# A change to a kernel

A Trainium2 kernel in raw Bass. Each change is traced through the code before it is run; then its result is given, and at the end why.

## The inputs

From the reference program:

~~~python
kernel_name = 'mk_seq_preln_d1_jaxref_r2_fc97ed'
_drawn_inputs = setup_inputs
def setup_inputs(seed: int=0):
    np.random.seed(seed)
    _w = jnp.asarray
    def _L0_attn_setup():
        import jax, jax.numpy as jnp
        import numpy as np
        EPS = 1e-08
        def unit_projection(x):
            f = jnp.fft.fft(x)
            f = f / (jnp.abs(f) + EPS)
            return jnp.fft.ifft(f).real
        def bind(a, b):
            return jnp.fft.ifft(jnp.fft.fft(a) * jnp.fft.fft(b)).real
        def unbind(s, a):
            return jnp.fft.ifft(jnp.fft.fft(s) * jnp.conj(jnp.fft.fft(a))).real
        key = jax.random.key(seed)
        B, S, D = (4, 2048, 512)
        ks = jax.random.split(key, 7)
        scale = 1.0 / np.sqrt(D)
        x = jax.random.normal(ks[0], (B, S, D), dtype=jnp.float32)
        Wq = jax.random.uniform(ks[1], (D, D), jnp.float32, -scale, scale)
        bq = jax.random.uniform(ks[2], (D,), jnp.float32, -scale, scale)
        Wk = jax.random.uniform(ks[3], (D, D), jnp.float32, -scale, scale)
        bk = jax.random.uniform(ks[4], (D,), jnp.float32, -scale, scale)
        Wv = jax.random.uniform(ks[5], (D, D), jnp.float32, -scale, scale)
        bv = jax.random.uniform(ks[6], (D,), jnp.float32, -scale, scale)
        return {'x': x, 'Wq': Wq, 'bq': bq, 'Wk': Wk, 'bk': bk, 'Wv': Wv, 'bv': bv}
    _L0_attn_in = _L0_attn_setup()
    def _L0_ffn_setup():
        import jax, jax.numpy as jnp
        import numpy as np
        DIM = 512
        DEPTH = 7
        PAR = 8
        N_NODES = 2 ** (DEPTH + 1) - 1
        WIDTH = PAR * N_NODES
        key = jax.random.key(seed)
        k1, k2, k3, k4 = jax.random.split(key, 4)
        init_k = float(np.sqrt(1.0 / DIM))
        init_k2 = float(np.sqrt(1.0 / ((DEPTH + 1) * PAR)))
        oldx = jax.random.normal(k1, (4, 1024, DIM), dtype=jnp.float32)
        W_in = jax.random.uniform(k2, (WIDTH, DIM), jnp.float32, -init_k, init_k)
        b_in = jax.random.uniform(k3, (WIDTH,), jnp.float32, -init_k, init_k)
        W_out = jax.random.uniform(k4, (DIM, WIDTH), jnp.float32, -init_k2, init_k2)
        return {'oldx': oldx, 'W_in': W_in, 'b_in': b_in, 'W_out': W_out}
    _L0_ffn_in = _L0_ffn_setup()
    _d = {'L0_attn_x': _L0_attn_in['x'], 'L0_attn_Wq': _L0_attn_in['Wq'], 'L0_attn_bq': _L0_attn_in['bq'], 'L0_attn_Wk': _L0_attn_in['Wk'], 'L0_attn_bk': _L0_attn_in['bk'], 'L0_attn_Wv': _L0_attn_in['Wv'], 'L0_attn_bv': _L0_attn_in['bv'], 'L0_ffn_W_in': _L0_ffn_in['W_in'], 'L0_ffn_b_in': _L0_ffn_in['b_in'], 'L0_ffn_W_out': _L0_ffn_in['W_out']}
    _x0 = _d['L0_attn_x']
    _d['L0_attn_x'] = jax.random.normal(jax.random.fold_in(jax.random.key(seed), 1), (2, 4096, 512), dtype=_x0.dtype)
    del _x0
    return _d
def setup_inputs(seed=0):
    import zlib
    import numpy as np
    out = dict(_drawn_inputs(seed))
    spreads = {}
    factors = {'L0_ffn_b_in': 5.354}
    for name, (base, spread) in spreads.items():
        noise = np.random.default_rng([zlib.crc32(name.encode()), seed]).standard_normal(out[name].shape)
        drawn = base * np.exp(spread * noise) if base else spread * noise
        out[name] = jnp.asarray(drawn.astype(out[name].dtype))
    for name, factor in factors.items():
        out[name] = (out[name] * factor).astype(out[name].dtype)
    return out
~~~

## The kernel

This version passes the check below. Parts that the changes do not touch are left out, as marked.

~~~python
from contextlib import ExitStack
import concourse.bass as bass
from concourse import mybir
P = 128
D = 512
KT = D // P
SEQ = 4096
TOK = 8192
T = 256
J = T // P
NB = TOK // T
SEQ_BLOCKS = SEQ // T
TREES = 8
NODES = 255
INNER = 127
WIDTH = TREES * 2 * P
HB = D // 2
NCOS = HB + 1
MIRRORED = list(range(NCOS)) + list(range(D - 1, NCOS - 1, -1))
ALU = mybir.AluOpType
ACT = mybir.ActivationFunctionType
F32 = mybir.dt.float32
F16 = mybir.dt.float16
I32 = mybir.dt.int32
AX_X = mybir.AxisListType.X
RMAX = bass.bass_isa.ReduceOp.max
X_SCALE = 2.0 ** 11
LN_EPS = 1e-5
UNIT_EPS = 1e-8
ONE_EXP = 1 << 23
TOP = 14
A_DOWN = 2.0 ** -10
TABLE_SCALE = 2.0 ** 14
IDFT_SCALE = 2.0 / D / TABLE_SCALE
Q, K, V, G_IN, G_OUT = range(5)
GROUPS = 5
SCALE_ORDER = (Q, G_IN, K, G_OUT, V)
TURN_Q, TURN_K, TURN_V, TURN_IN, TURN_OUT = (SCALE_ORDER.index(g) + 1 for g in (Q, K, V, G_IN, G_OUT))
PIECES = 4
PEEK_KEPT = 34
ARENA = 24064
class Pieces:
    count = 0
def build(nc, x, wq, wk, wv, b_qkv, w_in_t, b_in_t, w_out_t, dft, table_hi, table_lo, table_sp, ln_eps_d, ident_d, path_d,
          flags, keep_d, out):
    with ExitStack() as ctx:
        def sb(name, shape, dt=F32):
            return ctx.enter_context(nc.sbuf_tensor(name, shape, dt))
        def sem(name):
            return ctx.enter_context(nc.semaphore(name))
        wf_hi = sb("wf_hi", [P, 3, KT, D], F16)
        wf_lo = sb("wf_lo", [P, 3, KT, D], F16)
        win_mem = sb("win_mem", [P, KT * WIDTH])
        wout_mem = sb("wout_mem", [P, 2 * TREES * D])
        half = KT * WIDTH // 2
        win_hi = win_mem[:, 0:half].bitcast(F16).rearrange("p (k w) -> p k w", k=KT)
        win_lo = win_mem[:, half:].bitcast(F16).rearrange("p (k w) -> p k w", k=KT)
        wout_hi = wout_mem[:, 0:half].bitcast(F16).rearrange("p (m d) -> p m d", d=D)
# ... lines 59 to 64 left out
        flag = sb("flag", [P, 2])
        keep = sb("keep", [P, NB + 1])
        bias_f = sb("bias_f", [P, KT, 3])
        bias_im0 = sb("bias_im0", [P, 3])
        bias_in = sb("bias_in", [P, 2, TREES])
        thr = sb("thr", [P, TREES])
        eps_s = sb("eps_s", [P, 3])
        eps_sp = sb("eps_sp", [96, 1])
        ln_eps = sb("ln_eps", [P, 1])
        s_logit = sb("s_logit", [P, 1])
        s_act = sb("s_act", [P, 1])
        s_out = sb("s_out", [P, 1])
# ... lines 77 to 79 left out
        sc = sb("sc", [P, GROUPS])
        inv = sb("inv", [P, GROUPS])
        arena = sb("arena", [P, ARENA])
# ... lines 83 to 97 left out
        xr = take(J * D).rearrange("p (j d) -> p j d", j=J)
# ... lines 99 to 128 left out
        dft_s = ffn_mem[:, 0:2048].rearrange("p (k f) -> p k f", k=KT)
        wnat_s = ffn_mem[:, 2048:8192].rearrange("p (x k d) -> p x k d", x=3, k=KT)
        wout_s = ffn_mem
        peek_s = arena[:, 0:2 * TREES * D // 2]
        wf_s = arena[:, 4096:4096 + 3 * KT * D].rearrange("p (x k f) -> p x k f", x=3, k=KT)
        win_s = wout_mem[:, :]
        b_nat = sb("b_nat", [P, KT, 3])
        fb_s = sb("fb_s", [P, KT, 3])
        bank_a = [ctx.enter_context(nc.psum_tensor(f"bank_a{n}", [P, D], F32)) for n in range(3)]
        bank_b = [ctx.enter_context(nc.psum_tensor(f"bank_b{n}", [P, D], F32)) for n in range(2)]
        bank_c = [ctx.enter_context(nc.psum_tensor(f"bank_c{n}", [P, D], F32)) for n in range(3)]
        const_in = sem("const_in")
# ... lines 141 to 143 left out
        win_in = sem("win_in")
        peek_in = sem("peek_in")
        peek_abs = sem("peek_abs")
        wout_in = sem("wout_in")
        cleared = sem("cleared")
        fw_full = sem("fw_full")
        fw_copied = sem("fw_copied")
        fb_full = sem("fb_full")
        fb_copied = sem("fb_copied")
        scanned = sem("scanned")
        peak_kept = sem("peak_kept")
        grp_max = sem("grp_max")
        grp_all = sem("grp_all")
        grp_step = sem("grp_step")
        scaled = sem("scaled")
        consts_done = sem("consts_done")
        wf_hi_done = sem("wf_hi_done")
        wf_lo_done = sem("wf_lo_done")
# ... lines 162 to 224 left out
        def steps(eng, step):
            step(-1, False, True, True)
            step(0, True, True, True)
            with eng.Fori(1, NB - 2) as i:
                step(i, True, True, True)
            step(NB - 2, True, True, False)
            step(NB - 1, True, False, False)
        def chunks(flat):
            w = flat.shape[1] // PIECES
            return [flat[:, c * w:(c + 1) * w] for c in range(PIECES)]
        N_CONST = 7
        block = ctx.enter_context(nc.Block())
        @block.sync
        def _(sp):
            sp.dma_start(dft_s, dft.rearrange("(k p) f -> p k f", p=P)).then_inc(dft_in, 16)
            sp.dma_start(b_nat[:, :, :], b_qkv).then_inc(dft_in, 16)
            sp.dma_start(wnat_s[:, Q], wq.rearrange("(k p) d -> p k d", p=P)).then_inc(proj_in[Q], 16)
            sp.dma_start(ident[:, :], ident_d).then_inc(ident_in, 16)
            sp.dma_start(xa, x_v[0]).then_inc(x_loaded, 16)
            sp.dma_start(wnat_s[:, K], wk.rearrange("(k p) d -> p k d", p=P)).then_inc(proj_in[K], 16)
            sp.dma_start(wnat_s[:, V], wv.rearrange("(k p) d -> p k d", p=P)).then_inc(proj_in[V], 16)
            sp.dma_start(win_s.rearrange("p (k w) -> p k w", k=KT),
                         w_in_t.rearrange("(k p) w -> p k w", p=P)).then_inc(win_in, 16)
            sp.dma_start(bias_in[:, :, :], b_in_t.rearrange("p (c t) -> p c t", c=2)).then_inc(win_in, 16)
            sp.dma_start(path[:, :], path_d).then_inc(const_in, 16)
            sp.dma_start(flag[:, :], flags).then_inc(const_in, 16)
            sp.dma_start(keep[:, :], keep_d).then_inc(const_in, 16)
            sp.dma_start(tab_hi[:, :, :], table_hi.rearrange("(k p) n -> p k n", p=P)).then_inc(const_in, 16)
            sp.dma_start(tab_lo[:, :, :], table_lo.rearrange("(k p) n -> p k n", p=P)).then_inc(const_in, 16)
            sp.dma_start(tab_sp[:, :], table_sp).then_inc(const_in, 16)
            sp.dma_start(ln_eps[:, :], ln_eps_d).then_inc(const_in, 16)
            w_out_v = w_out_t.rearrange("(m p) d -> p m d", p=P)
            for h in range(2):
                if h:
                    sp.wait_ge(peak_kept, PEEK_KEPT)
                sp.dma_start(peek_s.rearrange("p (m d) -> p m d", d=D),
                             w_out_v[:, h * TREES:(h + 1) * TREES, :]).then_inc(peek_in, 16)
            sp.wait_ge(fw_full, 3 * KT)
            sp.wait_ge(fb_full, 1)
            sp.dma_start(wout_s.rearrange("p (m d) -> p m d", d=D), w_out_v).then_inc(wout_in, 16)
            def held(value):
                return value if isinstance(value, int) else sp.snap(sp.to_reg(value))
            def step(i, ffn, attn, nxt):
                n = i + 1
                normalised, copied, loaded = held(J * (n + 1)), held(16 * (n + 1)), held(16 * (n + 1))
                residual, first, second = held(J * i + J), held(J * i + 1), held(J * i + 2)
                if attn:
                    sp.wait_ge(consts_done, 1)
                    if ffn:
                        sp.wait_ge(x1_ready, residual)
                    sp.wait_ge(x_loaded, loaded)
                    sp.dma_start(xr, xa).then_inc(xr_ready, 16)
                if nxt:
                    sp.wait_ge(consts_done, 1)
                    sp.wait_ge(ln1_done, normalised)
                    sp.wait_ge(xr_ready, copied)
                    sp.dma_start(xa, x_v[n + 1]).then_inc(x_loaded, 16)
                if ffn:
                    for j, have in enumerate((first, second)):
                        sp.wait_ge(consts_done, 1)
                        sp.wait_ge(y_ready, have)
                        sp.dma_start(out_v[i][:, j, :], y[:, j, :]).then_inc(y_stored, 16)
            steps(sp, step)
            sp.wait_ge(y_stored, 16 * J * NB)
# ... lines 289 to 439 left out
        def _(act):
            def std(n, mv, rs, have, done):
                act.wait_ge(have, J * (n + 1))
                act.activation(rs[:, :], mv[:, :, 1], ACT.Sqrt, bias=ln_eps[:, 0:1],
                               scale=X_SCALE ** -2).then_inc(done, 1)
            def high(bank, dst, full, count, done):
                act.wait_ge(full, count)
                act.activation(dst, bank[:, :].rearrange("p (k t) -> p k t", k=2), ACT.Copy).then_inc(done, 1)
# ... lines 448 to 467 left out
            def root(n, q):
                act.wait_ge(ss_ready, 3 * n + q + 1)
                act.activation(mag[:, q], mag[:, q], ACT.Sqrt).then_inc(root_ready, 1)
# ... lines 471 to 478 left out
            def act_high(i, t):
                act.wait_ge(masked_ready, TREES * i + t + 1)
                act.activation(a_hi[:, 2 * t:2 * t + 2, :],
                               masked[:, t % 2, :].rearrange("p (c t) -> p c t", c=2), ACT.Copy,
                               scale=s_act[:, 0:1]).then_inc(a_hi_ready, 1)
            def fold_copy(g):
                act.wait_ge(fw_full, g + 1)
                act.activation(wf_s[:, g // KT, g % KT, :], bank_c[g % 3][:, :], ACT.Copy).then_inc(fw_copied, 1)
            def weight_high(src, dst, g, turn, done):
                act.wait_ge(scaled, turn)
                act.activation(dst, src, ACT.Copy, scale=sc[:, g:g + 1]).then_inc(done, 1)
            def projection_high(q, turn):
                weight_high(wf_s[:, q].rearrange("p k f -> p (k f)"), wf_hi[:, q].rearrange("p k f -> p (k f)"),
                            q, turn, wf_hi_done)
            def win_high(c):
                weight_high(chunks(win_s)[c], chunks(win_hi.rearrange("p k w -> p (k w)"))[c], G_IN, TURN_IN,
                            win_hi_done)
            def wout_high(c):
                if c == 0:
                    act.wait_ge(win_hi_done, PIECES)
                    act.wait_ge(win_lo_done, PIECES)
                    act.wait_ge(wout_in, 16)
                weight_high(chunks(wout_s)[c], chunks(wout_hi.rearrange("p m d -> p (m d)"))[c], G_OUT, TURN_OUT,
                            wout_hi_done)
            fold_copy(0)
            act.wait_ge(const_in, 16 * N_CONST)
            std(0, mv1, rs1, ln1_mv, ln1_std)
            for g in (1, 2, 3, 4):
                fold_copy(g)
            for h in range(2):
                high(bank_b[h], xt_hi[:, 2 * h:2 * h + 2, :], t1_full, h + 1, xt_hi_ready)
            fold_copy(5)
            projection_high(Q, TURN_Q)
            for g, h in ((6, 0), (7, 1)):
                fold_copy(g)
                act.wait_ge(peek_in, 16 * (h + 1))
                act.activation(peek_s, peek_s, ACT.Abs).then_inc(peek_abs, 1)
            for g in (8, 9):
                fold_copy(g)
            projection_high(K, TURN_K)
            fold_copy(10)
            win_high(0)
            win_high(1)
            fold_copy(11)
            win_high(2)
            projection_high(V, TURN_V)
            win_high(3)
            act.wait_ge(consts_done, 1)
            act.wait_ge(wf_lo_done, 3)
            def step(i, ffn, attn, nxt):
                n = i + 1
                if ffn:
                    std(i, mv2, rs2, ln2_mv, ln2_std)
                if attn:
                    evac_re(n, Q)
                    evac_im(n, Q)
                    square(n, Q)
                    evac_re(n, K)
                    root(n, Q)
                    evac_im(n, K)
                    square(n, K)
                if ffn:
                    if isinstance(i, int) and i == 0:
                        act.wait_ge(wout_lo_done, PIECES)
                    for h in range(2):
                        high(bank_c[h], x2t_hi[:, 2 * h:2 * h + 2, :], t2_full, 2 * i + 1 + h, x2t_hi_ready)
                if nxt:
                    std(n + 1, mv1, rs1, ln1_mv, ln1_std)
                if attn:
                    evac_re(n, V)
                    root(n, K)
                    evac_im(n, V)
                    square(n, V)
                    act.activation(sp_den[:, :], sp_raw[:, :], ACT.Abs).then_inc(sp_abs_ready, 1)
                    root(n, V)
                    if not ffn:
                        for c in range(PIECES):
                            wout_high(c)
                if ffn:
                    for t in range(TREES):
                        silu(i, t)
                        if t:
                            act_high(i, t - 1)
                    act_high(i, TREES - 1)
                if nxt:
                    for h in range(2):
                        high(bank_c[h], xt_hi[:, 2 * h:2 * h + 2, :], t1_full, 2 * n + 3 + h, xt_hi_ready)
                if attn:
                    act.wait_ge(z_sum, n + 1)
                    act.activation(z_hi[:, 0:2, :], prod[:, 0], ACT.Copy).then_inc(z_hi_ready, 1)
                    act.activation(z_hi[:, 2:4, :], prod[:, 2], ACT.Copy).then_inc(z_hi_ready, 1)
            steps(act, step)
        @block.gpsimd
        def _(pool):
            pool.memset(mx[:, :, :, :], 0.0).then_inc(cleared, 1)
            pool.memset(sp_raw[:, :], 1.0)
            pool.memset(zero[:, :], 0.0)
            pool.memset(carry[:, :], 0.0)
            pool.memset(sp_carry[:, :], 0.0).then_inc(cleared, 1)
            for turn, g in enumerate(SCALE_ORDER):
                pool.wait_ge(grp_max, turn + 1)
                pool.partition_all_reduce(mxa[:, g:g + 1], mxp[:, g:g + 1], P, RMAX).then_inc(grp_all, 1)
            def sum_squares(n, q):
                pool.wait_ge(sq_ready, 3 * n + q + 1)
                pool.tensor_tensor(mag[:, q].rearrange("p c t -> p (c t)"), sq[:, 0:2].rearrange("p c t -> p (c t)"), sq[:, 2:4].rearrange("p c t -> p (c t)"), ALU.add).then_inc(ss_ready, 1)
            def add_eps(n, q):
                pool.wait_ge(consts_done, 1)
                pool.wait_ge(root_ready, 3 * n + q + 1)
                pool.tensor_scalar(mag[:, q], mag[:, q], eps_s[:, q:q + 1], 1.0, ALU.add, ALU.mult).then_inc(den_ready, 1)
            def step(i, ffn, attn, nxt):
                n = i + 1
                if attn:
                    for q in (Q, K):
                        sum_squares(n, q)
                        add_eps(n, q)
                    pool.wait_ge(rinv_ready, 6 * n + 2)
                    pool.tensor_tensor(raw[:, Q, 0:2], raw[:, Q, 0:2], mag[:, Q], ALU.mult)
                    pool.tensor_tensor(raw[:, Q, 2:4], raw[:, Q, 2:4], mag[:, Q], ALU.mult).then_inc(q_hat_ready, 1)
                    sum_squares(n, V)
                    add_eps(n, V)
                    pool.wait_ge(hat_ready, 2 * n + 2)
                    kr, ki, vr, vi = raw[:, K, 0:2], raw[:, K, 2:4], raw[:, V, 0:2], raw[:, V, 2:4]
                    if not isinstance(n, int) or n:
                        pool.wait_ge(z_hi_ready, 2 * n)
                        pool.wait_ge(z_lo_ready, n)
                    pool.tensor_tensor(prod[:, 0], kr, vr, ALU.mult)
                    pool.tensor_tensor(prod[:, 1], ki, vi, ALU.mult)
                    pool.tensor_tensor(prod[:, 2], kr, vi, ALU.mult)
                    pool.tensor_tensor(prod[:, 3], ki, vr, ALU.mult).then_inc(bound, 1)
                    pool.wait_ge(cum_ready, n + 1)
                    pool.wait_ge(q_hat_ready, n + 1)
                    qr, qi, sr, si = raw[:, Q, 0:2], raw[:, Q, 2:4], cum[:, 0:2], cum[:, 2:4]
                    pool.tensor_tensor(prod[:, 0], sr, qr, ALU.mult)
                    pool.tensor_tensor(prod[:, 1], si, qi, ALU.mult)
                    pool.tensor_tensor(prod[:, 2], si, qr, ALU.mult)
                    pool.tensor_tensor(prod[:, 3], sr, qi, ALU.mult).then_inc(z_prod, 1)
                    pool.wait_ge(z_prod, n + 1)
                    pool.tensor_tensor(prod[:, 0], prod[:, 0], prod[:, 1], ALU.add)
                    pool.tensor_tensor(prod[:, 2], prod[:, 2], prod[:, 3], ALU.subtract).then_inc(z_sum, 1)
                    pool.wait_ge(z_hi_ready, 2 * n + 1)
                    pool.wait_ge(z_sum, n + 1)
                    pool.tensor_tensor(z_lo[:, 0:2], prod[:, 0], z_hi[:, 0:2], ALU.subtract)
                    pool.wait_ge(z_hi_ready, 2 * n + 2)
                    pool.tensor_tensor(z_lo[:, 2:4], prod[:, 2], z_hi[:, 2:4], ALU.subtract).then_inc(z_lo_ready, 1)
            steps(pool, step)
        @block.vector
        def _(dve):
# ... lines 626 to 641 left out
            def low(bank, hi, lo, have, count, done):
                dve.wait_ge(have, count)
                dve.tensor_tensor(lo, bank[:, :].rearrange("p (k t) -> p k t", k=2), hi,
                                  ALU.subtract).then_inc(done, 1)
            def inverse(n, q, h):
                dve.wait_ge(den_ready, 3 * n + q + 1)
                dve.reciprocal(mag[:, q, h], mag[:, q, h]).then_inc(rinv_ready, 1)
# ... lines 649 to 665 left out
            def running_sum(n):
                dve.wait_ge(bound, n + 1)
                if not isinstance(n, int) or n:
                    dve.wait_ge(carry_ready, 2 * n)
                for c in range(2):
                    dve.tensor_tensor_scan(cum[:, c, :], prod[:, 0, c], prod[:, 1, c], carry[:, c:c + 1],
                                           ALU.add, ALU.subtract)
                for c in range(2):
                    ins = dve.tensor_tensor_scan(cum[:, 2 + c, :], prod[:, 2, c], prod[:, 3, c],
                                                 carry[:, 2 + c:3 + c], ALU.add, ALU.add)
                ins.then_inc(cum_ready, 1)
                dve.wait_ge(sp_kv_ready, n + 1)
                dve.tensor_tensor_scan(sp_cum[:, :], sp_kv[:, :], zero[:, :], sp_carry[0:1, 0:1],
                                       ALU.add, ALU.add).then_inc(sp_cum_ready, 1)
                dve.wait_ge(cum_ready, n + 1)
                dve.wait_ge(sp_cum_ready, n + 1)
                kp = keep[:, bass.ds(n + 1, 1)]
                dve.tensor_scalar(carry[:, :], cum[:, :, T - 1], kp, None, ALU.mult).then_inc(carry_ready, 1)
                dve.tensor_scalar(sp_carry[:, :], sp_cum[:, T - 1:T], keep[0:1, bass.ds(n + 1, 1)], None,
                                  ALU.mult).then_inc(carry_ready, 1)
            def special_product(n):
                dve.tensor_tensor(sp_z[:, :], sp_cum[:, :], sp_hat[:, Q, :], ALU.mult).then_inc(sp_z_ready, 1)
                dve.wait_ge(sp_z_ready, n + 1)
                dve.tensor_scalar(sp_z_hi[:, :], sp_z[:, :], 1.0, None, ALU.mult).then_inc(sp_z_hi_ready, 1)
                dve.wait_ge(sp_z_hi_ready, n + 1)
                dve.tensor_tensor(sp_z_lo[:, :], sp_z[:, :], sp_z_hi[:, :], ALU.subtract).then_inc(sp_z_lo_ready, 1)
# ... lines 692 to 722 left out
            def result(i, j, bank):
                dve.wait_ge(out_full, J * i + j + 1)
                if not isinstance(i, int) or i:
                    dve.wait_ge(y_stored, 16 * (J * i - 1 + j) if j else 16 * J * i)
                dve.scalar_tensor_tensor(out=y[:, j, :], in0=bank[:, :], scalar=s_out[:, 0:1], in1=x1[:, j, :],
                                         op0=ALU.mult, op1=ALU.add).then_inc(y_ready, 1)
            pieces = Pieces()
            def peak(data0, data1, g, column, signed=True):
                n = data0.shape[-1]
                for least, op in enumerate((ALU.max, ALU.min) if signed else (ALU.max,)):
                    if pieces.count:
                        dve.wait_ge(peak_kept, pieces.count)
                    dve.tensor_tensor_scan(scan_out[:, 0:n], data0, data1, 0.0, op, op).then_inc(scanned, 1)
                    dve.wait_ge(scanned, pieces.count + 1)
                    dve.tensor_scalar(mx[:, g, least, column:column + 1], scan_out[:, n - 1:n],
                                      -1.0 if least else 1.0, None, ALU.mult).then_inc(peak_kept, 1)
                    pieces.count += 1
            def peak_of(flat, g, column, signed=True):
                n = flat.shape[1] // 2
                peak(flat[:, 0:n], flat[:, n:], g, column, signed)
            def fold_peak(g):
                dve.wait_ge(fw_copied, g + 1)
                peak_of(wf_s[:, g // KT, g % KT, :], g // KT, g % KT)
            def scale_group(g):
                turn = SCALE_ORDER.index(g)
                dve.wait_ge(peak_kept, pieces.count)
                dve.tensor_reduce(mxp[:, g:g + 1], mx[:, g, :, :].rearrange("p s c -> p (s c)"), AX_X, ALU.max).then_inc(grp_max, 1)
                dve.wait_ge(grp_all, turn + 1)
                e = mxa[:, g:g + 1].bitcast(I32)
                dve.tensor_scalar(e, e, 0x7F800000, None, ALU.bitwise_and).then_inc(grp_step, 1)
                dve.wait_ge(grp_step, 2 * turn + 1)
                dve.tensor_scalar(e, e, float(30 * ONE_EXP), None, ALU.max).then_inc(grp_step, 1)
                dve.wait_ge(grp_step, 2 * turn + 2)
                dve.tensor_scalar(inv[:, g:g + 1].bitcast(I32), e, -float(TOP * ONE_EXP), None, ALU.add)
                dve.tensor_scalar(sc[:, g:g + 1].bitcast(I32), e, -1.0, float((254 + TOP) * ONE_EXP), ALU.mult,
                                  ALU.add).then_inc(scaled, 1)
            def weight_low(src, hi, lo, g, have, count, done):
                dve.wait_ge(have, count)
                dve.wait_ge(scaled, SCALE_ORDER.index(g) + 1)
                dve.scalar_tensor_tensor(out=lo, in0=src, scalar=sc[:, g:g + 1], in1=hi, op0=ALU.mult,
                                         op1=ALU.subtract).then_inc(done, 1)
            def projection_low(q):
                weight_low(wf_s[:, q], wf_hi[:, q], wf_lo[:, q], q, wf_hi_done, q + 1, wf_lo_done)
            def win_low(c):
                weight_low(chunks(win_s)[c], chunks(win_hi.rearrange("p k w -> p (k w)"))[c],
                           chunks(win_lo.rearrange("p k w -> p (k w)"))[c], G_IN, win_hi_done, c + 1, win_lo_done)
            def wout_low(c):
                weight_low(chunks(wout_s)[c], chunks(wout_hi.rearrange("p m d -> p (m d)"))[c],
                           chunks(wout_lo.rearrange("p m d -> p (m d)"))[c], G_OUT, wout_hi_done, c + 1,
                           wout_lo_done)
            dve.wait_ge(fb_full, 1)
            dve.tensor_copy(fb_s[:, :, :].rearrange("p k x -> p (k x)"), bank_a[0][:, 0:3 * KT]).then_inc(fb_copied, 1)
            dve.wait_ge(fb_copied, 1)
            dve.wait_ge(cleared, 2)
            for q in (Q, K, V):
                peak(fb_s[:, 0:2, q], fb_s[:, 2:4, q], q, KT)
            fold_peak(0)
# ... lines 780 to 787 left out
                low(bank_b[h], xt_hi[:, 2 * h:2 * h + 2, :], xt_lo[:, 2 * h:2 * h + 2, :], xt_hi_ready, h + 1, xt_lo_ready)
            fold_peak(5)
            projection_low(Q)
            dve.wait_ge(win_in, 16 * 2)
            for c, piece in enumerate(chunks(win_s)):
                peak_of(piece, G_IN, c)
            peak(bias_in[:, 0, :], bias_in[:, 1, :], G_IN, PIECES)
            scale_group(G_IN)
            fold_peak(6)
            fold_peak(7)
            scale_group(K)
            for h in range(2):
                dve.wait_ge(peek_abs, h + 1)
                for c in range(2):
                    peak_of(peek_s[:, c * 2048:(c + 1) * 2048], G_OUT, 2 * h + c, signed=False)
                assert h or pieces.count == PEEK_KEPT
            scale_group(G_OUT)
            fold_peak(8)
            projection_low(K)
            fold_peak(9)
            fold_peak(10)
            win_low(0)
            win_low(1)
            fold_peak(11)
            scale_group(V)
            win_low(2)
            projection_low(V)
            dve.wait_ge(const_in, 16 * N_CONST)
            dve.wait_ge(scaled, GROUPS)
            for q in (Q, K, V):
                dve.tensor_scalar(bias_f[:, :, q], fb_s[:, :, q], sc[:, q:q + 1], X_SCALE, ALU.mult, ALU.mult)
                dve.tensor_scalar(eps_sp[32 * q:32 * q + 32, :], sc[32 * q:32 * q + 32, q:q + 1],
                                  UNIT_EPS * X_SCALE, None, ALU.mult)
            dve.tensor_scalar(thr[:, :], bias_in[:, 0, :], sc[:, G_IN:G_IN + 1], -X_SCALE, ALU.mult,
                              ALU.mult).then_inc(grp_step, 1)
            dve.tensor_scalar(s_out[:, :], inv[:, G_IN:G_IN + 1], inv[:, G_OUT:G_OUT + 1], 1.0 / A_DOWN, ALU.mult,
                              ALU.mult)
            dve.tensor_scalar(s_logit[:, :], inv[:, G_IN:G_IN + 1], 1.0 / X_SCALE, None, ALU.mult)
            dve.tensor_scalar(s_act[:, :], sc[:, G_IN:G_IN + 1], A_DOWN, None, ALU.mult)
            dve.tensor_scalar(eps_s[:, :], sc[:, 0:3], UNIT_EPS * X_SCALE, None, ALU.mult)
            dve.wait_ge(grp_step, 2 * GROUPS + 1)
            dve.tensor_scalar(thr[:, :], thr[:, :], flag[:, 1:2], None, ALU.subtract)
            dve.tensor_scalar(bias_im0[:, :], bias_f[:, 2, :], flag[:, 0:1], None, ALU.mult).then_inc(consts_done, 1)
            win_low(3)
            def step(i, ffn, attn, nxt):
                n = i + 1
                between = {0: lambda: inverse(n, K, 0), 1: lambda: inverse(n, K, 1), 2: lambda: scale(n, K),
                           3: lambda: inverse(n, V, 0), 5: lambda: inverse(n, V, 1), 7: lambda: scale(n, V)}
                if ffn:
                    if not isinstance(i, int) or i:
                        dve.wait_ge(y_ready, J * i)
                    for j in range(J):
                        dve.wait_ge(idft_full, J * i + j + 1)
                        dve.wait_ge(xr_ready, 16 * (i + 1))
                        residual(i, j)
                    dve.wait_ge(x1_ready, J * i + J)
                    stats(i, x1, st2, mv2, ln2_stat, ln2_mv)
                    normalise(i, x1, xn2, mv2, rs2, ln2_std, ln2_rstd, ln2_done)
                if nxt:
                    dve.wait_ge(x_loaded, 16 * (n + 2))
                    stats(n + 1, xa, st1, mv1, ln1_stat, ln1_mv)
                if attn:
                    for h in range(2):
                        inverse(n, Q, h)
                if ffn:
                    for h in range(2):
                        low(bank_c[h], x2t_hi[:, 2 * h:2 * h + 2, :], x2t_lo[:, 2 * h:2 * h + 2, :], x2t_hi_ready,
                            2 * i + 1 + h, x2t_lo_ready)
                if nxt:
                    normalise(n + 1, xa, xn1, mv1, rs1, ln1_std, ln1_rstd, ln1_done)
                for t in range(TREES):
                    if ffn:
                        decide(i, t)
                        if t >= 1:
                            mask(i, t - 1)
                        if t >= 2:
                            act_low(i, t - 2)
                    if attn and t in between:
                        between[t]()
                if ffn:
                    mask(i, TREES - 1)
                    act_low(i, TREES - 2)
                    act_low(i, TREES - 1)
                if nxt:
                    for h in range(2):
                        low(bank_c[h], xt_hi[:, 2 * h:2 * h + 2, :], xt_lo[:, 2 * h:2 * h + 2, :], xt_hi_ready,
                            2 * n + 3 + h, xt_lo_ready)
                if attn:
                    special_inverse(n)
                    special_unit(n)
                    if not ffn:
                        for c in (0, 1):
                            wout_low(c)
                    running_sum(n)
                    if not ffn:
                        for c in (2, 3):
                            wout_low(c)
                    special_product(n)
                if ffn:
                    result(i, 0, bank_c[2])
                    result(i, 1, bank_b[0])
            steps(dve, step)
def constants():
# ... lines 891 to 919 left out
    keep = np.ones((P, NB + 1), np.float32)
    keep[:, ::SEQ_BLOCKS] = 0.0
    return {"dft": fwd.astype(np.float32), "table_hi": hi, "table_lo": lo, "table_sp": special,
            "ln_eps": np.full((P, 1), LN_EPS * X_SCALE ** -2, np.float32),
            "ident": np.eye(P, dtype=np.float32), "path": path, "flags": flags, "keep": keep}
def kernel(L0_attn_x, L0_attn_Wq, L0_attn_bq, L0_attn_Wk, L0_attn_bk, L0_attn_Wv, L0_attn_bv, L0_ffn_W_in,
           L0_ffn_b_in, L0_ffn_W_out):
# ... lines 927 to 932 left out
        return np.insert(w, INNER, 0, axis=-1)
# ... lines 934 to 939 left out
        "b_qkv": np.ascontiguousarray(np.stack([tile_columns(b) for b in (L0_attn_bq, L0_attn_bk, L0_attn_bv)], 2)),
# ... lines 941 to 947 left out
    aps = [nc.dram_tensor(f"in_{name}", a.shape, mybir.dt.from_np(a.dtype), kind="ExternalInput").ap()
           for name, a in arrays.items()]
    out = nc.dram_tensor("out", (TOK, D), F32, kind="ExternalOutput").ap()
# ... lines 951 to 956 left out
~~~

## The check

Each version is built for the chip and then run in the instruction-level simulator with its race detector on. The run must end, and the outputs must be finite and agree with the reference within bounds. A version can fail by a data race, a semaphore race, a deadlock, NaN or inf, wrong values, a read of memory that it has not written, or a refusal by the build. The simulator fills memory that was never written with NaN and refuses most reads of bytes that still belong to an earlier tile. The race detector takes semaphore waits and drains, with what follows from them, as order. Queue order serves between TensorE's matmuls and transposes, except in the row-tile case below; on another engine it does not order a compute instruction's write after an earlier compute instruction's read, whatever the distance. It also counts as data races, when nothing orders them, two engines on one PSUM bank and 32-partition quadrant, reads included; two matmuls from different row tiles of one tiling mode into one bank and quadrant; and two Pool instructions in which different Q7 cores both read or both write the same 16 partitions, the cores being counted from each operand's start partition. A wait on an engine's compute instruction covers its earlier compute instructions. Most reads of SBUF or PSUM bytes last written under another tensor's name are refused, padding included.

## Change 1, to the kernel above

~~~diff
--- before.py
+++ after.py
@@ -34,14 +34,14 @@
 IDFT_SCALE = 2.0 / D / TABLE_SCALE
 Q, K, V, G_IN, G_OUT = range(5)
 GROUPS = 5
-SCALE_ORDER = (Q, G_IN, K, G_OUT, V)
-TURN_Q, TURN_K, TURN_V, TURN_IN, TURN_OUT = (SCALE_ORDER.index(g) + 1 for g in (Q, K, V, G_IN, G_OUT))
 PIECES = 4
-PEEK_KEPT = 34
+FOLD_KEPT = [6 + g + 1 for g in range(7)] + [15, 17, 19, 24, 28]
+WIN_KEPT = [14, 16, 18, 20]
+PEEK_KEPT = 27
 ARENA = 24064
 class Pieces:
     count = 0
-def build(nc, x, wq, wk, wv, b_qkv, w_in_t, b_in_t, w_out_t, dft, table_hi, table_lo, table_sp, ln_eps_d, ident_d, path_d,
+def build(nc, x, wq, wk, wv, b_qkv, w_in_t, b_in_t, w_out_t, dft, table_hi, table_lo, table_sp, ident_d, path_d,
           flags, keep_d, out):
     with ExitStack() as ctx:
         def sb(name, shape, dt=F32):
@@ -129,7 +129,9 @@
         dft_s = ffn_mem[:, 0:2048].rearrange("p (k f) -> p k f", k=KT)
         wnat_s = ffn_mem[:, 2048:8192].rearrange("p (x k d) -> p x k d", x=3, k=KT)
         wout_s = ffn_mem
-        peek_s = arena[:, 0:2 * TREES * D // 2]
+        peek_s = win_mem[:, :]
+        fold_abs = xr.rearrange("p j d -> p (j d)")
+        win_abs = arena[:, 0:4096]
         wf_s = arena[:, 4096:4096 + 3 * KT * D].rearrange("p (x k f) -> p x k f", x=3, k=KT)
         win_s = wout_mem[:, :]
         b_nat = sb("b_nat", [P, KT, 3])
@@ -148,6 +150,10 @@
         cleared = sem("cleared")
         fw_full = sem("fw_full")
         fw_copied = sem("fw_copied")
+        fold_abs_ready = sem("fold_abs_ready")
+        win_abs_ready = sem("win_abs_ready")
+        biases_scaled = sem("biases_scaled")
+        ffn_consts_done = sem("ffn_consts_done")
         fb_full = sem("fb_full")
         fb_copied = sem("fb_copied")
         scanned = sem("scanned")
@@ -232,7 +238,7 @@
         def chunks(flat):
             w = flat.shape[1] // PIECES
             return [flat[:, c * w:(c + 1) * w] for c in range(PIECES)]
-        N_CONST = 7
+        N_CONST = 6
         block = ctx.enter_context(nc.Block())
         @block.sync
         def _(sp):
@@ -252,13 +258,8 @@
             sp.dma_start(tab_hi[:, :, :], table_hi.rearrange("(k p) n -> p k n", p=P)).then_inc(const_in, 16)
             sp.dma_start(tab_lo[:, :, :], table_lo.rearrange("(k p) n -> p k n", p=P)).then_inc(const_in, 16)
             sp.dma_start(tab_sp[:, :], table_sp).then_inc(const_in, 16)
-            sp.dma_start(ln_eps[:, :], ln_eps_d).then_inc(const_in, 16)
             w_out_v = w_out_t.rearrange("(m p) d -> p m d", p=P)
-            for h in range(2):
-                if h:
-                    sp.wait_ge(peak_kept, PEEK_KEPT)
-                sp.dma_start(peek_s.rearrange("p (m d) -> p m d", d=D),
-                             w_out_v[:, h * TREES:(h + 1) * TREES, :]).then_inc(peek_in, 16)
+            sp.dma_start(peek_s.rearrange("p (m d) -> p m d", d=D), w_out_v).then_inc(peek_in, 16)
             sp.wait_ge(fw_full, 3 * KT)
             sp.wait_ge(fb_full, 1)
             sp.dma_start(wout_s.rearrange("p (m d) -> p m d", d=D), w_out_v).then_inc(wout_in, 16)
@@ -482,47 +483,66 @@
                                masked[:, t % 2, :].rearrange("p (c t) -> p c t", c=2), ACT.Copy,
                                scale=s_act[:, 0:1]).then_inc(a_hi_ready, 1)
             def fold_copy(g):
-                act.wait_ge(fw_full, g + 1)
                 act.activation(wf_s[:, g // KT, g % KT, :], bank_c[g % 3][:, :], ACT.Copy).then_inc(fw_copied, 1)
-            def weight_high(src, dst, g, turn, done):
-                act.wait_ge(scaled, turn)
+            def weight_high(src, dst, g, done):
+                act.wait_ge(scaled, g + 1)
                 act.activation(dst, src, ACT.Copy, scale=sc[:, g:g + 1]).then_inc(done, 1)
-            def projection_high(q, turn):
+            def projection_high(q):
+                act.wait_ge(fw_copied, KT * (q + 1))
                 weight_high(wf_s[:, q].rearrange("p k f -> p (k f)"), wf_hi[:, q].rearrange("p k f -> p (k f)"),
-                            q, turn, wf_hi_done)
+                            q, wf_hi_done)
             def win_high(c):
-                weight_high(chunks(win_s)[c], chunks(win_hi.rearrange("p k w -> p (k w)"))[c], G_IN, TURN_IN,
+                if c == 0:
+                    act.wait_ge(peak_kept, PEEK_KEPT)
+                weight_high(chunks(win_s)[c], chunks(win_hi.rearrange("p k w -> p (k w)"))[c], G_IN,
                             win_hi_done)
             def wout_high(c):
                 if c == 0:
                     act.wait_ge(win_hi_done, PIECES)
                     act.wait_ge(win_lo_done, PIECES)
                     act.wait_ge(wout_in, 16)
-                weight_high(chunks(wout_s)[c], chunks(wout_hi.rearrange("p m d -> p (m d)"))[c], G_OUT, TURN_OUT,
+                weight_high(chunks(wout_s)[c], chunks(wout_hi.rearrange("p m d -> p (m d)"))[c], G_OUT,
                             wout_hi_done)
-            fold_copy(0)
-            act.wait_ge(const_in, 16 * N_CONST)
+            def fold_magnitude(g):
+                if g >= 2:
+                    act.wait_ge(peak_kept, FOLD_KEPT[g - 2])
+                act.activation(fold_abs[:, (g % 2) * D:(g % 2 + 1) * D], bank_c[g % 3][:, :],
+                               ACT.Abs).then_inc(fold_abs_ready, 1)
+            def fold_tile(g):
+                act.wait_ge(fw_full, g + 1)
+                fold_magnitude(g)
+                fold_copy(g)
+            def win_magnitude(c):
+                if c == 0:
+                    act.wait_ge(peak_kept, FOLD_KEPT[5])
+                    act.wait_ge(win_in, 16 * 2)
+                if c >= 2:
+                    act.wait_ge(peak_kept, WIN_KEPT[c - 2])
+                act.activation(win_abs[:, (c % 2) * 2048:(c % 2 + 1) * 2048], chunks(win_s)[c], ACT.Abs).then_inc(win_abs_ready, 1)
+            def peek_magnitude(c):
+                act.wait_ge(peek_in, 16)
+                act.activation(chunks(peek_s)[c], chunks(peek_s)[c], ACT.Abs).then_inc(peek_abs, 1)
+            fold_tile(0)
+            act.wait_ge(cleared, 2)
             std(0, mv1, rs1, ln1_mv, ln1_std)
             for g in (1, 2, 3, 4):
-                fold_copy(g)
+                fold_tile(g)
             for h in range(2):
                 high(bank_b[h], xt_hi[:, 2 * h:2 * h + 2, :], t1_full, h + 1, xt_hi_ready)
-            fold_copy(5)
-            projection_high(Q, TURN_Q)
-            for g, h in ((6, 0), (7, 1)):
-                fold_copy(g)
-                act.wait_ge(peek_in, 16 * (h + 1))
-                act.activation(peek_s, peek_s, ACT.Abs).then_inc(peek_abs, 1)
-            for g in (8, 9):
-                fold_copy(g)
-            projection_high(K, TURN_K)
-            fold_copy(10)
+            fold_tile(5)
+            projection_high(Q)
+            for g, c in ((6, 0), (7, 1), (8, 2), (9, 3)):
+                fold_tile(g)
+                win_magnitude(c)
+            projection_high(K)
+            peek_magnitude(0)
+            fold_tile(10)
+            for c in (1, 2, 3):
+                peek_magnitude(c)
+            fold_tile(11)
+            projection_high(V)
             win_high(0)
             win_high(1)
-            fold_copy(11)
-            win_high(2)
-            projection_high(V, TURN_V)
-            win_high(3)
             act.wait_ge(consts_done, 1)
             act.wait_ge(wf_lo_done, 3)
             def step(i, ffn, attn, nxt):
@@ -540,6 +560,7 @@
                 if ffn:
                     if isinstance(i, int) and i == 0:
                         act.wait_ge(wout_lo_done, PIECES)
+                        act.wait_ge(ffn_consts_done, 1)
                     for h in range(2):
                         high(bank_c[h], x2t_hi[:, 2 * h:2 * h + 2, :], t2_full, 2 * i + 1 + h, x2t_hi_ready)
                 if nxt:
@@ -552,6 +573,8 @@
                     act.activation(sp_den[:, :], sp_raw[:, :], ACT.Abs).then_inc(sp_abs_ready, 1)
                     root(n, V)
                     if not ffn:
+                        for c in (2, 3):
+                            win_high(c)
                         for c in range(PIECES):
                             wout_high(c)
                 if ffn:
@@ -571,12 +594,13 @@
         @block.gpsimd
         def _(pool):
             pool.memset(mx[:, :, :, :], 0.0).then_inc(cleared, 1)
+            pool.memset(ln_eps[:, :], LN_EPS * X_SCALE ** -2).then_inc(cleared, 1)
             pool.memset(sp_raw[:, :], 1.0)
             pool.memset(zero[:, :], 0.0)
             pool.memset(carry[:, :], 0.0)
             pool.memset(sp_carry[:, :], 0.0).then_inc(cleared, 1)
-            for turn, g in enumerate(SCALE_ORDER):
-                pool.wait_ge(grp_max, turn + 1)
+            for g in range(GROUPS):
+                pool.wait_ge(grp_max, g + 1)
                 pool.partition_all_reduce(mxa[:, g:g + 1], mxp[:, g:g + 1], P, RMAX).then_inc(grp_all, 1)
             def sum_squares(n, q):
                 pool.wait_ge(sq_ready, 3 * n + q + 1)
@@ -737,28 +761,36 @@
                     dve.tensor_scalar(mx[:, g, least, column:column + 1], scan_out[:, n - 1:n],
                                       -1.0 if least else 1.0, None, ALU.mult).then_inc(peak_kept, 1)
                     pieces.count += 1
-            def peak_of(flat, g, column, signed=True):
+            def peak_of(flat, g, column):
                 n = flat.shape[1] // 2
-                peak(flat[:, 0:n], flat[:, n:], g, column, signed)
+                peak(flat[:, 0:n], flat[:, n:], g, column, signed=False)
             def fold_peak(g):
-                dve.wait_ge(fw_copied, g + 1)
-                peak_of(wf_s[:, g // KT, g % KT, :], g // KT, g % KT)
+                dve.wait_ge(fold_abs_ready, g + 1)
+                peak_of(fold_abs[:, (g % 2) * D:(g % 2 + 1) * D], g // KT, g % KT)
+                assert pieces.count == FOLD_KEPT[g]
+            def win_peak(c):
+                dve.wait_ge(win_abs_ready, c + 1)
+                peak_of(win_abs[:, (c % 2) * 2048:(c % 2 + 1) * 2048], G_IN, c)
+                assert pieces.count == WIN_KEPT[c]
+            def peek_peak(c):
+                dve.wait_ge(peek_abs, c + 1)
+                peak_of(chunks(peek_s)[c], G_OUT, c)
+                assert c < PIECES - 1 or pieces.count == PEEK_KEPT
             def scale_group(g):
-                turn = SCALE_ORDER.index(g)
                 dve.wait_ge(peak_kept, pieces.count)
                 dve.tensor_reduce(mxp[:, g:g + 1], mx[:, g, :, :].rearrange("p s c -> p (s c)"), AX_X, ALU.max).then_inc(grp_max, 1)
-                dve.wait_ge(grp_all, turn + 1)
+                dve.wait_ge(grp_all, g + 1)
                 e = mxa[:, g:g + 1].bitcast(I32)
                 dve.tensor_scalar(e, e, 0x7F800000, None, ALU.bitwise_and).then_inc(grp_step, 1)
-                dve.wait_ge(grp_step, 2 * turn + 1)
+                dve.wait_ge(grp_step, 2 * g + 1)
                 dve.tensor_scalar(e, e, float(30 * ONE_EXP), None, ALU.max).then_inc(grp_step, 1)
-                dve.wait_ge(grp_step, 2 * turn + 2)
+                dve.wait_ge(grp_step, 2 * g + 2)
                 dve.tensor_scalar(inv[:, g:g + 1].bitcast(I32), e, -float(TOP * ONE_EXP), None, ALU.add)
                 dve.tensor_scalar(sc[:, g:g + 1].bitcast(I32), e, -1.0, float((254 + TOP) * ONE_EXP), ALU.mult,
                                   ALU.add).then_inc(scaled, 1)
             def weight_low(src, hi, lo, g, have, count, done):
                 dve.wait_ge(have, count)
-                dve.wait_ge(scaled, SCALE_ORDER.index(g) + 1)
+                dve.wait_ge(scaled, g + 1)
                 dve.scalar_tensor_tensor(out=lo, in0=src, scalar=sc[:, g:g + 1], in1=hi, op0=ALU.mult,
                                          op1=ALU.subtract).then_inc(done, 1)
             def projection_low(q):
@@ -773,7 +805,7 @@
             dve.wait_ge(fb_full, 1)
             dve.tensor_copy(fb_s[:, :, :].rearrange("p k x -> p (k x)"), bank_a[0][:, 0:3 * KT]).then_inc(fb_copied, 1)
             dve.wait_ge(fb_copied, 1)
-            dve.wait_ge(cleared, 2)
+            dve.wait_ge(cleared, 1)
             for q in (Q, K, V):
                 peak(fb_s[:, 0:2, q], fb_s[:, 2:4, q], q, KT)
             fold_peak(0)
@@ -788,47 +820,43 @@
                 low(bank_b[h], xt_hi[:, 2 * h:2 * h + 2, :], xt_lo[:, 2 * h:2 * h + 2, :], xt_hi_ready, h + 1, xt_lo_ready)
             fold_peak(5)
             projection_low(Q)
-            dve.wait_ge(win_in, 16 * 2)
-            for c, piece in enumerate(chunks(win_s)):
-                peak_of(piece, G_IN, c)
+            for c, g in enumerate((6, 7, 8, 9)):
+                fold_peak(g)
+                if g == 7:
+                    scale_group(K)
+                win_peak(c)
             peak(bias_in[:, 0, :], bias_in[:, 1, :], G_IN, PIECES)
-            scale_group(G_IN)
-            fold_peak(6)
-            fold_peak(7)
-            scale_group(K)
-            for h in range(2):
-                dve.wait_ge(peek_abs, h + 1)
-                for c in range(2):
-                    peak_of(peek_s[:, c * 2048:(c + 1) * 2048], G_OUT, 2 * h + c, signed=False)
-                assert h or pieces.count == PEEK_KEPT
-            scale_group(G_OUT)
-            fold_peak(8)
             projection_low(K)
-            fold_peak(9)
+            peek_peak(0)
             fold_peak(10)
-            win_low(0)
-            win_low(1)
+            for c in (1, 2, 3):
+                peek_peak(c)
             fold_peak(11)
             scale_group(V)
-            win_low(2)
             projection_low(V)
             dve.wait_ge(const_in, 16 * N_CONST)
-            dve.wait_ge(scaled, GROUPS)
             for q in (Q, K, V):
-                dve.tensor_scalar(bias_f[:, :, q], fb_s[:, :, q], sc[:, q:q + 1], X_SCALE, ALU.mult, ALU.mult)
+                dve.wait_ge(scaled, q + 1)
+                ins = dve.tensor_scalar(bias_f[:, :, q], fb_s[:, :, q], sc[:, q:q + 1], X_SCALE, ALU.mult, ALU.mult)
                 dve.tensor_scalar(eps_sp[32 * q:32 * q + 32, :], sc[32 * q:32 * q + 32, q:q + 1],
                                   UNIT_EPS * X_SCALE, None, ALU.mult)
+            ins.then_inc(biases_scaled, 1)
+            dve.tensor_scalar(eps_s[:, :], sc[:, 0:3], UNIT_EPS * X_SCALE, None, ALU.mult)
+            dve.wait_ge(biases_scaled, 1)
+            dve.tensor_scalar(bias_im0[:, :], bias_f[:, 2, :], flag[:, 0:1], None, ALU.mult).then_inc(consts_done, 1)
+            scale_group(G_IN)
+            scale_group(G_OUT)
+            dve.wait_ge(scaled, GROUPS)
             dve.tensor_scalar(thr[:, :], bias_in[:, 0, :], sc[:, G_IN:G_IN + 1], -X_SCALE, ALU.mult,
-                              ALU.mult).then_inc(grp_step, 1)
+                              ALU.mult).then_inc(biases_scaled, 1)
             dve.tensor_scalar(s_out[:, :], inv[:, G_IN:G_IN + 1], inv[:, G_OUT:G_OUT + 1], 1.0 / A_DOWN, ALU.mult,
                               ALU.mult)
             dve.tensor_scalar(s_logit[:, :], inv[:, G_IN:G_IN + 1], 1.0 / X_SCALE, None, ALU.mult)
             dve.tensor_scalar(s_act[:, :], sc[:, G_IN:G_IN + 1], A_DOWN, None, ALU.mult)
-            dve.tensor_scalar(eps_s[:, :], sc[:, 0:3], UNIT_EPS * X_SCALE, None, ALU.mult)
-            dve.wait_ge(grp_step, 2 * GROUPS + 1)
-            dve.tensor_scalar(thr[:, :], thr[:, :], flag[:, 1:2], None, ALU.subtract)
-            dve.tensor_scalar(bias_im0[:, :], bias_f[:, 2, :], flag[:, 0:1], None, ALU.mult).then_inc(consts_done, 1)
-            win_low(3)
+            dve.wait_ge(biases_scaled, 2)
+            dve.tensor_scalar(thr[:, :], thr[:, :], flag[:, 1:2], None, ALU.subtract).then_inc(ffn_consts_done, 1)
+            win_low(0)
+            win_low(1)
             def step(i, ffn, attn, nxt):
                 n = i + 1
                 between = {0: lambda: inverse(n, K, 0), 1: lambda: inverse(n, K, 1), 2: lambda: scale(n, K),
@@ -876,13 +904,13 @@
                     special_inverse(n)
                     special_unit(n)
                     if not ffn:
-                        for c in (0, 1):
+                        for c in (2, 3):
+                            win_low(c)
+                    running_sum(n)
+                    special_product(n)
+                    if not ffn:
+                        for c in range(PIECES):
                             wout_low(c)
-                    running_sum(n)
-                    if not ffn:
-                        for c in (2, 3):
-                            wout_low(c)
-                    special_product(n)
                 if ffn:
                     result(i, 0, bank_c[2])
                     result(i, 1, bank_b[0])
@@ -920,7 +948,6 @@
     keep = np.ones((P, NB + 1), np.float32)
     keep[:, ::SEQ_BLOCKS] = 0.0
     return {"dft": fwd.astype(np.float32), "table_hi": hi, "table_lo": lo, "table_sp": special,
-            "ln_eps": np.full((P, 1), LN_EPS * X_SCALE ** -2, np.float32),
             "ident": np.eye(P, dtype=np.float32), "path": path, "flags": flags, "keep": keep}
 def kernel(L0_attn_x, L0_attn_Wq, L0_attn_bq, L0_attn_Wk, L0_attn_bk, L0_attn_Wv, L0_attn_bv, L0_ffn_W_in,
            L0_ffn_b_in, L0_ffn_W_out):
~~~

### Trace

1. The hunks, in order.
   - Constants: `SCALE_ORDER` and the `TURN_*` names go; `FOLD_KEPT`, `WIN_KEPT` and `PEEK_KEPT = 27` come; `ln_eps_d` leaves `build`.
   - Buffers: `peek_s` moves from the arena to `win_mem`; `fold_abs` is the bytes of `xr`; `win_abs` is `arena[:, 0:4096]`.
   - Semaphores: `fold_abs_ready`, `win_abs_ready`, `biases_scaled` and `ffn_consts_done` are added. `N_CONST` goes from 7 to 6.
   - SP: the `ln_eps` load goes; one peek DMA replaces two.
   - ACT: magnitudes for fold, win and peek pieces; waits in `projection_high` and `win_high(0)`; `win_high(2)` and `(3)` move into the `not ffn` step.
   - Pool: a memset of `ln_eps`; groups scaled in index order.
   - DVE: unsigned peaks over magnitudes, constants split in two, `win_low(2)` and `(3)` moved into the `not ffn` step, and all `wout_low` after `special_product`.
   - `constants()` drops `ln_eps`.

2. Peak counts. `peak` adds 2 when signed and 1 otherwise. The three `fb_s` peaks give 6. Folds 0 to 6 end at 7 to 13. Then win 0 is 14, fold 7 is 15, win 1 is 16, fold 8 is 17, win 2 is 18, fold 9 is 19 and win 3 is 20. The signed `bias_in` peak gives 22, peek 0 gives 23, fold 10 gives 24, peeks 1 to 3 give 25 to 27, and fold 11 gives 28. These equal `FOLD_KEPT`, `WIN_KEPT` and `PEEK_KEPT`. Folds 1 to 4 lie in left-out lines, but the count must fit the assertion at fold 5.

3. Constants loaded. The loads left on `const_in` are path, flag, keep, tab_hi, tab_lo and tab_sp, six of them, which matches `N_CONST = 6`. `ln_eps` is now written by a Pool memset, the second `cleared` increment, and ACT runs `act.wait_ge(cleared, 2)` before `std(0, ...)`. Written before read.

4. Does DVE's weaker `dve.wait_ge(cleared, 1)` leave `zero`, `carry` and `sp_carry` unordered? `running_sum` reads them after `dve.wait_ge(grp_all, g + 1)`. That increment comes from a Pool compute instruction later than all the memsets, and a wait on an engine's compute instruction covers its earlier compute instructions. Ordered.

5. Group order. DVE calls K after fold 7, V after fold 11, then G_IN and G_OUT; Q lies in left-out lines, before `projection_low(Q)`. With indices 0 to 4, `grp_all` g+1, `grp_step` 2g+1 and 2g+2, and `scaled` g+1 line up with Pool's `for g in range(GROUPS)`. The extra `thr` increment moved to `biases_scaled`: 1 after the biases, 2 after `thr`. Consistent.

6. Staging buffers. `fold_abs` halves alternate, and `fold_magnitude(g)` waits `FOLD_KEPT[g - 2]`, so the earlier scan has finished. `win_abs` halves wait `WIN_KEPT[c - 2]`. `win_mem` holds the peek until `win_high(0)`, which waits for 27. Whether `xr` meets `win_abs` or `wf_s` inside the arena depends on `take` lines left out; that stays open.

7. Moved waits. `win_in` is now awaited by ACT in `win_magnitude(0)`. DVE reads `bias_in` after `win_abs_ready`, which follows that wait. `projection_high` now has `act.wait_ge(fw_copied, KT * (q + 1))` for its own writes to `wf_s`. Both reads are covered.

8. Setup progress. ACT reaches win 2 needing 14, fold 9 needing 15 and win 3 needing 16; DVE gives each without needing a later ACT item. `projection_low(K)` needs `wf_hi_done` 2, which ACT gives before peek 0. After fold 11, ACT does `projection_high(V)`, then `win_high(0)` and `(1)`, which need `scaled` 4. DVE gives `consts_done`, scales G_IN and G_OUT, and runs `win_low(0)` and `win_low(1)`. Setup ends with `win_hi_done` 2 and `win_lo_done` 2; before the change both reached 4 here.

9. First trip, `step(-1, False, True, True)`, so n = 0, on ACT. After `root(n, V)` it runs `win_high(2)`, `win_high(3)`, then `wout_high(0)`, whose lines are `act.wait_ge(win_hi_done, PIECES)` and `act.wait_ge(win_lo_done, PIECES)`. The second needs 4, so two more `win_low` calls must finish. Only after the four `wout_high` calls does ACT reach `if nxt:` and `high(bank_c[h], ..., t1_full, 2 * n + 3 + h, xt_hi_ready)`.

10. Where does DVE run `win_low(2)` and `(3)` in that trip? Its order is: the `nxt` stats, `inverse(n, Q, h)`, normalise, the `between` calls, then `if nxt: low(bank_c[h], ..., xt_hi_ready, 2 * n + 3 + h, xt_lo_ready)`, then `special_inverse`, `special_unit`, then `win_low(2)` and `(3)`. `low` opens with `dve.wait_ge(have, count)`, here `xt_hi_ready` >= 3.

11. Who raises `xt_hi_ready` to 3? Setup's two `high` calls leave it at 2. The third is the `high` in this same ACT step, behind `wout_high(0)`. So ACT holds at `win_lo_done` >= 4 with the value 2, and DVE holds at `xt_hi_ready` >= 3 with the value 2. Each needs what lies behind the other's wait. The engine streams run in program order; the Trainium skill gives ScalarE and VectorE strict FIFO queues, so neither can reach past its wait. The cycle does not depend on timing.

12. Could another place supply either count? Every `win_low` call is printed: 0 and 1 before the steps, 2 and 3 in the step. The old `win_low(3)` before the steps is deleted. `xt_hi` is written by ACT's `high` alone in what is shown. Earlier, `wout_high(0)` found `win_lo_done` 4 from setup, so ACT passed on to `high`. The change removed that slack.

13. Remaining place: `wout_low` after `special_product`. No printed ACT wait before z_hi needs it; `wout_lo_done` is awaited in step 0. That move alone would hold.

14. Weighing. The open arena question of step 6 is only possible. The ACT and DVE cycle in the first step follows from printed lines and is certain on every schedule. The forecast is that the run stops with ACT at `win_lo_done` and DVE at `xt_hi_ready`.

Verdict before the run: it deadlocks (chance of passing: 3 in 100).

### Result

The version deadlocked.

~~~text
DeadlockException: Deadlock detected!
simulate(): machine quiescent with 13 timeline(s) still parked — deadlock:
  Core 0: DVE waits for ACT, ACT waits for DVE.
  The program has branches, so an instruction said to be still to come may never run.
  Core 0: DVE is stuck at I-3496 (TensorTensor, kernel.py:668): xt_hi_ready (Sem140) is 2 and must be >= 3. ACT I-2609 (Activation, kernel.py:448) would add 1, but comes 5 instructions after I-2600, where ACT is stuck; 5 more instructions would add to it.
  Core 0: ACT is stuck at I-2600 (EventSemaphore, just before kernel.py:489): win_lo_done (Sem129) is 2 and must be >= 4. DVE I-3511 (TensorScalarPtr, kernel.py:794) would add 1, but comes 9 instructions after I-3496, where DVE is stu
~~~

## Trying a fix

Steps 9 to 11 already found this cycle. DVE's wait for xt_hi_ready at 3, holding 2, is the `nxt` `low` in front of `win_low(2)`; ACT's wait for win_lo_done at 4, also holding 2, is `wout_high(0)` in front of the `high` that would supply 3.

~~~diff
--- before.py
+++ after.py
@@ -897,4 +897,7 @@
                     act_low(i, TREES - 2)
                     act_low(i, TREES - 1)
+                if attn and not ffn:
+                    for c in (2, 3):
+                        win_low(c)
                 if nxt:
                     for h in range(2):
@@ -904,7 +907,4 @@
                     special_inverse(n)
                     special_unit(n)
-                    if not ffn:
-                        for c in (2, 3):
-                            win_low(c)
                     running_sum(n)
                     special_product(n)
~~~

DVE now runs `win_low(2)` and `win_low(3)` before `low`. They need win_hi_done 3 and 4, which ACT gives before `wout_high(0)`, so win_lo_done reaches 4 and ACT comes to `high`. The counts stay the same. The remaining risk is hidden: `wout_low` now ends the first trip, so a left-out buffer of step 0 that shares `ffn_mem` could be written without a wait on those reads. Left-out arena offsets are a smaller risk. Chance of passing: 77 in 100.

The patched version passed the check.

The pass confirms that `low` was what held `win_low(2)` and `win_low(3)` back; the patched version was not run on a chip. The patch cures the cycle and adds no wait. It gives up only the place of those calls after `special_unit`, while the deferral into the first trip stays. ACT's `wout_high` loop could instead move behind its `high`. The risk in `ffn_mem` rested on left-out lines, and the check reported nothing there.

## Why change 1 failed

The rule is that two in-order engines stop for good when each one's wait stands ahead of the increment that the other needs. It follows from the program order of the two streams. Before the change, setup ran `win_low(0)` to `win_low(3)`, so the waits inside ACT's `wout_high` loop, in the same place as now, never depended on DVE's progress inside the step.

A chip would hang as well: the Trainium skill's "Debugging Trainium Hangs" lists unsatisfiable semaphore waits as a cause. No chip run is shown.

The trace in hindsight. The forecast was right, and steps 9 to 11 decided it.

Step 6 left open whether `xr`, used as `fold_abs`, meets `win_abs` or `wf_s`, because `take` is left out. The deadlock did not answer that. The patched version keeps all three buffers and passed, so the check found no fault from their placement, though the offsets remain unprinted. Its run also bears out what step 2 inferred for folds 1 to 4 and the place that step 5 gave to Q's scaling, as far as the count assertions and the group order depend on them.

Step 13 is supported too: the patched version keeps every `wout_low` after `special_product` and passed. That move was not run without the rest of the change.

To carry over. When a change moves a producer later on one engine, list every wait that stands ahead of it there, and check whether the increments for those waits lie, directly or through a third engine, behind the other engine's wait for that producer. Where work moves out of setup into a step, as here, begin with the first trip and the counts that setup leaves.
